# A change to a kernel

A Trainium2 kernel in raw Bass. Each change is traced through the code before it is run; then its result is given, and at the end why.

## The inputs

From the reference program:

~~~python
kernel_name = 'mk_perceiver_d1_seqx_r2_09b28c'
~~~

The reference program's inputs, by name, type and shape:

~~~text
x: float32 [8, 128, 512]
ctx_1024: float32 [8, 2048, 512]
L0_xattn_Wq: float32 [512, 512]
L0_xattn_Wk: float32 [512, 512]
L0_xattn_Wv: float32 [512, 512]
L0_xattn_Wo: float32 [512, 512]
L0_xattn_bo: float32 [512]
L0_attn_wq: float32 [512, 1024]
L0_attn_wk_down: float32 [512, 64]
L0_attn_wv_down: float32 [512, 64]
L0_attn_wk_up: float32 [32, 128]
L0_attn_wv_up: float32 [32, 128]
L0_attn_wo: float32 [1024, 512]
L0_ffn_Wg: float32 [512, 8]
L0_ffn_Wu: float32 [8, 512, 1024]
L0_ffn_Wd: float32 [8, 1024, 512]
L0_ffn_W1: float32 [512, 1024]
L0_ffn_W2: float32 [1024, 512]
~~~

## The kernel

This version passes the check below. Parts that the changes do not touch are left out, as marked.

~~~python
from contextlib import ExitStack
import concourse.bass as bass
from concourse import mybir
F32 = mybir.dt.float32
F32R = mybir.dt.float32r
U32 = mybir.dt.uint32
ALU = mybir.AluOpType
ACT = mybir.ActivationFunctionType
AX_X = mybir.AxisListType.X
P = 128
EPS = 1e-5
B, T, D = 8, 128, 512
# ... lines 13 to 16 left out
E, F = 8, 1024
MAX_TILES = B * T // P + (2 * B * T - E) // P + E
ROWS = MAX_TILES + 2
DC = D // P
# ... lines 21 to 26 left out
AHEAD = 1
CH = 8
def weight_chunk(up, down, i):
    if i < DC:
        return up[:, i, :]
    return down[:, 2 * (i - DC):2 * (i - DC) + 2, :].rearrange("p f n -> p (f n)")
def weight_source(up_ap, down_ap, i):
    if i < DC:
        return up_ap[i * P:(i + 1) * P, :]
    return down_ap[2 * (i - DC) * P:2 * (i - DC + 1) * P, :].rearrange("(f p) n -> p f n", p=P)
def raw_chunk(raw_u, raw_d, i):
    if i < DC:
        return raw_u[:, i, :]
    return raw_d[:, 2 * (i - DC):2 * (i - DC) + 2, :]
def cross_attention(nc, x_ap, ctx_ap, wq_ap, wk_ap, wv_ap, wxo_ap, q_dram, o_dram, rows_dram, wxo, wxo_in):
    with ExitStack() as ctx:
        def sb(name, shape, dt):
            return ctx.enter_context(nc.sbuf_tensor(name, shape, dt))
        def sem(name):
            return ctx.enter_context(nc.semaphore(name))
        wk = sb("wk", [P, 2, DC, D], F32R)
        wv = sb("wv", [P, 2, DC, D], F32R)
# ... lines 49 to 52 left out
        vt = sb("vt", [P, MT, D], F32)
        qa = sb("qa", [P, XH, T], F32R)
        qb = sb("qb", [P, XH, T], F32R)
# ... lines 56 to 59 left out
        one = sb("one", [P, 1], F32)
# ... lines 61 to 69 left out
        x_all = probs[:, :, :].rearrange("p a (b d) -> p (a b) d", d=D)
# ... lines 71 to 73 left out
        zero = pT_flat[:, 1, M - D:M]
# ... lines 75 to 104 left out
        raw_in = [sem("raw_in0"), sem("raw_in1")]
        hi_done = sem("hi_done")
# ... lines 107 to 127 left out
        HT = HB * T
# ... lines 129 to 133 left out
        def _(sp):
            def load_ctx(b, k, slot):
                sp.dma_start(stage[:, slot], ctx_ap[bass.ds(b, 1), k // 2, :, 2 * (k % 2):2 * (k % 2) + 2, :]
                             .rearrange("o p c m -> (o p) c m")).then_inc(raw_in[slot], 16)
            def load_weight(raw, ap, i, count):
                sp.dma_start(raw[:, 2 * i:2 * i + 2, :], ap[2 * i * P:(2 * i + 2) * P, :].rearrange("(c p) n -> p c n", p=P)) \
# ... lines 140 to 145 left out
            sp.dma_start(x_all[:, 0:HB], x_ap[0:HB].rearrange("b t d -> t b d")).then_inc(x_in[0], 16)
            for k in range(2, 4):
                sp.wait_ge(first_split, k - 1)
                load_ctx(0, k, k % 2)
            sp.dma_start(wq, wq_ap.rearrange("(c p) n -> p c n", p=P)).then_inc(wq_in, 16)
            sp.dma_start(x_all[:, HB:B], x_ap[HB:B].rearrange("b t d -> t b d")).then_inc(x_in[1], 16)
            for k in range(4, LB):
                sp.wait_ge(split_done, k - 1)
                load_ctx(0, k, k % 2)
            sp.wait_ge(zero_ok, 1)
            for n in range(B * T // P, ROWS):
                sp.dma_start(rows_dram[n], zero).then_inc(zeroed, 16)
            sp.dma_start(wxo[:, :, :], wxo_ap.rearrange("(c p) n -> p c n", p=P)).then_inc(wxo_in, 16)
            with sp.Fori(1, B) as b:
                for k in range(LB):
                    sp.wait_ge(split_done, b * LB + (k - 1))
                    load_ctx(b, k, k % 2)
            sp.wait_ge(zeroed, 16 * (ROWS - B * T // P))
            sp.wait_ge(wxo_in, 16)
        @block.gpsimd
        def _(pool):
            for count in (s_done, exp_done, pT_even, pT_odd, r_copied, on_done, o_stored):
                pool.sem_inc(count, AHEAD)
            pool.sem_inc(split_done, 2)
            pool.memset(one[:, :], 1.0).then_inc(ident_ok, 1)
# ... lines 171 to 173 left out
            pool.affine_select(out=ident[:, :], in_=ident[:, :], compare_op=ALU.not_equal, fill=1.0, base=0,
                               pattern=[[-1, P]], channel_multiplier=1).then_inc(ident_ok, 1)
            pool.wait_ge(ident_ok, 4)
            def split(hi, lo, raw, done, before):
                nc.gpsimd.tensor_tensor(hi, raw, one[:, 0:1].unsqueeze(2).broadcast_to([P, 2, QT]),
                                        ALU.mult).then_inc(hi_done, 1)
                pool.wait_ge(hi_done, before + 1)
                nc.gpsimd.tensor_tensor(lo, raw, hi, ALU.subtract).then_inc(done, 1)
            def split_ctx(b, k):
# ... lines 183 to 185 left out
                pool.wait_ge(raw_in[k % 2], b * (16 * LB // 2) + 16 * (k // 2 + 1))
# ... lines 187 to 203 left out
            with pool.Fori(1, B) as b:
# ... lines 205 to 207 left out
        def _(pe):
# ... lines 209 to 241 left out
            def batch(b, opening):
                def scores(h):
                    for j in range(4):
                        if h == 0:
                            pe.wait_ge(k_lo, b * (NQ * PAIRS) + ((NQ - 1) * PAIRS + j + 1))
                        else:
                            pe.wait_ge(exp_done, AHEAD + b * (2 * XH) + (2 * (h - 1) + j // 2 + 1))
# ... lines 249 to 253 left out
                pe.wait_ge(exp_done, AHEAD + b * (2 * XH))
# ... lines 255 to 286 left out
                def transposes(h):
                    e = h % 2
                    for j in range(4):
                        if j % 2 == 0:
                            pe.wait_ge(exp_done, AHEAD + b * (2 * XH) + (2 * h + j // 2 + 1))
# ... lines 292 to 294 left out
                        elif n == 2:
                            pe.wait_ge(r_copied, b + AHEAD)
                        else:
                            h3, j3 = (n - 3) // 4, (n - 3) % 4
                            pe.wait_ge((pT_even, pT_odd)[h3 % 2], AHEAD + b * MT + (4 * (h3 // 2) + j3 + 1))
# ... lines 300 to 303 left out
                def values(p, part):
                    if p == 0 and part == 0:
                        pe.wait_ge(on_done, AHEAD + b)
                        pe.wait_ge(v_copied, (b + 1) * MT)
                    pe.wait_ge(pT_even, AHEAD + b * MT + (4 * p + 2 * (part + 1)))
                    pe.wait_ge(pT_odd, AHEAD + b * MT + (4 * p + 2 * (part + 1)))
# ... lines 310 to 335 left out
            with pe.Fori(1, B) as b:
                batch(b, False)
        @block.scalar
        def _(act):
            act.sem_inc(proj_done, 2 * GQ)
            for i in range(2):
# ... lines 342 to 344 left out
                act.wait_ge(raw_in[i], 16)
# ... lines 346 to 357 left out
            def load_queries(b):
                for w, dst in enumerate((qa, qb)):
                    d = dst[:, :, :].bitcast(F32).rearrange("p (h e) t -> p h e t", e=2)
                    for e in range(2):
                        for to in range(2):
                            act.dma_start(d[to * XD:(to + 1) * XD, :, e, :],
                                          q_dram[w, :, e * XD:(e + 1) * XD, bass.ds(b * T, T)]
                                          .rearrange("h p t -> p h t")).then_inc(q_in, 16)
            def batch(b, opening):
# ... lines 367 to 372 left out
                if not opening:
                    act.wait_ge(s_done, AHEAD + b * (2 * XH))
# ... lines 375 to 401 left out
                if opening:
                    act.wait_ge(zeroed, 16 * (ROWS - B * T // P))
# ... lines 404 to 409 left out
                act.wait_ge(on_done, AHEAD + b + 1)
                act.dma_start(o_dram[bass.ds(b, 1)].rearrange("o p h t -> (o p) h t"), on[:, :, :]) \
                    .then_inc(o_stored, 16)
            batch(0, True)
            with act.Fori(1, B) as b:
                batch(b, False)
            act.wait_ge(o_stored, AHEAD + 16 * B)
        @block.vector
        def _(dve):
# ... lines 419 to 426 left out
            def statistics(half):
# ... lines 428 to 436 left out
                nc.vector.tensor_scalar(rstd[:, half * HB:(half + 1) * HB], mv[:, half * HB:(half + 1) * HB, 1], EPS,
                                        None, ALU.add).then_inc(bn_done, 1)
            def normalise(half):
                dve.wait_ge(rstd_done, half + 1)
                for n in range(half * HB, (half + 1) * HB):
                    nc.vector.tensor_scalar(x_all[:, n, :], x_all[:, n, :], mv[:, n, 0:1], rstd[:, n:n + 1],
                                            ALU.subtract, ALU.mult).then_inc(xn_done, 1)
            def copy_xT(n):
# ... lines 445 to 448 left out
                nc.vector.tensor_copy(xnT[:, :, i * T:(i + 1) * T], spare[i % 2].rearrange("p (c t) -> p c t", c=DC)) \
# ... lines 450 to 455 left out
            def batch(b, opening):
# ... lines 457 to 481 left out
                def maxes(h):
                    for j in range(2):
                        dve.wait_ge(s_done, AHEAD + b * (2 * XH) + (2 * h + j + 1))
# ... lines 485 to 487 left out
                    nc.vector.tensor_scalar(nmax[:, h:h + 1], smax[:, h, 0:1], smax[:, h, 1:2], -X_SCALE,
                                            ALU.max, ALU.mult).then_inc(nmax_done, 1)
# ... lines 490 to 497 left out
                dve.wait_ge(exp_done, AHEAD + (b + 1) * (2 * XH))
                nc.vector.tensor_tensor(rtot[:, :], rsum[:, :, 0], rsum[:, :, 1], ALU.add).then_inc(sum_done, 1)
# ... lines 500 to 502 left out
                dve.wait_ge(o_stored, AHEAD + b * 16)
# ... lines 504 to 507 left out
                dve.wait_ge(r_copied, b + (AHEAD + 1))
                nc.vector.tensor_tensor(on[:, :, :], ps_o[:, :, :], on[:, :, :], ALU.mult).then_inc(on_done, 1)
            batch(0, True)
            with dve.Fori(1, B) as b:
                batch(b, False)
def self_attention(nc, x_ap, bo_ap, wxo, wxo_in, wq_ap, wkd_ap, wvd_ap, wku_ap, wvu_ap, wo_ap, wg_ap, up_ap, down_ap,
                   o_dram, rows_dram, x2, xn3, logits, raw_u, raw_d, hu, hd, raw_in, hi_done, one):
    with ExitStack() as ctx:
        def sb(name, shape, dt=F32):
            return ctx.enter_context(nc.sbuf_tensor(name, shape, dt))
        def sem(name):
            return ctx.enter_context(nc.semaphore(name))
# ... lines 520 to 522 left out
        wo = sb("wo2", [P, SH, D])
# ... lines 524 to 528 left out
        wqlT = sb("wqlT", [P, SKV, D])
        wql = sb("wql", [P, DC, SKV, RL])
        wol = sb("wol", [P, SKV, D])
        wg = sb("wg", [P, DC, E])
        bo = sb("bo", [P, D])
# ... lines 534 to 538 left out
        hold = sb("hold", [P, 1])
        o_in = sb("o_in", [P, B, PAIRS, P])
        xnT = sb("xnT", [P, B, DC, T])
        qlT = sb("qlT", [P, SKV, B * T])
        vl = sb("vl", [P, B, SKV * LAT])
        sm = sb("sm", [P, 2, SKV, REP, T])
        pT = sb("pT2", [P, SKV, REP, T])
        uT = sb("uT", [P, SKV, T])
# ... lines 547 to 554 left out
        wqT = qlT[:, :, :].rearrange("p g (a n) -> p (g a) n", n=D)
# ... lines 556 to 614 left out
        def copy(ins, name):
            ins.then_inc(copied[PLACE[name][0]], 1)
# ... lines 617 to 622 left out
        consts = sem("consts")
# ... lines 624 to 640 left out
        def _(sp):
            sp.dma_start(bo[:, :], bo_ap.rearrange("(a n) -> a n", a=1).broadcast_to([P, D])).then_inc(bo_in, 16)
            for i, ap in enumerate((wku_ap, wvu_ap)):
                sp.dma_start(wup[:, i, :], ap).then_inc(wup_in, 16)
            sp.wait_ge(x_got[1], 16)
            sp.dma_start(wq[:, :, :], wq_ap.rearrange("(c p) n -> p c n", p=P)).then_inc(wq_in, 16)
            for w, ap in ((wkd, wkd_ap), (wvd, wvd_ap)):
                sp.dma_start(w[:, :, :], ap.rearrange("(c p) n -> p c n", p=P)).then_inc(wkv_in, 16)
            sp.dma_start(wo[:, :, :], wo_ap.rearrange("(c p) n -> p c n", p=P)).then_inc(wo_in, 16)
            sp.dma_start(wg[:, :, :], wg_ap.rearrange("(c p) n -> p c n", p=P)).then_inc(wg_in, 16)
            for i in range(CH):
                sp.dma_start(raw_chunk(raw_u, raw_d, i), weight_source(up_ap[0], down_ap[0], i)) \
                    .then_inc(raw_in[i], 16)
            sp.wait_ge(xn_done, 2 * B)
            sp.dma_start(rows_dram[0:B].rearrange("s t d -> t s d"), xn3[:, :, :]).then_inc(xn3_stored, 16)
            sp.wait_ge(xn3_stored, 16)
            for i in range(CH):
                sp.wait_ge(raw_in[i], 16)
        @block.gpsimd
        def _(pool):
            pool.memset(mhalf[:, :], -0.5).then_inc(consts, 1)
            pool.memset(ident[:, :], 0.0).then_inc(consts, 1)
            pool.memset(mask[:, :], 0.0).then_inc(consts, 1)
            pool.memset(one[:, :], 1.0).then_inc(one_set, 1)
            pool.wait_ge(consts, 3)
            pool.affine_select(out=ident[:, :], in_=ident[:, :], compare_op=ALU.not_equal, fill=1.0, base=0,
                               pattern=[[-1, P]], channel_multiplier=1).then_inc(consts, 1)
            pool.affine_select(out=mask[:, :], in_=mask[:, :], compare_op=ALU.is_ge, fill=-(2.0 ** 100), base=0,
                               pattern=[[-1, P]], channel_multiplier=1).then_inc(consts, 1)
            pool.wait_ge(bo_in, 16)
            for s in range(B):
                pool.wait_ge(x_got[s // HB], 16)
                nc.gpsimd.tensor_tensor(x2[:, s, :], x2[:, s, :], bo[:, :], ALU.add).then_inc(xb_done, 1)
# ... lines 674 to 678 left out
            for s in range(B):
# ... lines 680 to 683 left out
                pool.wait_ge(raw_in[s], 16)
                nc.gpsimd.tensor_tensor(weight_chunk(hu, hd, s), weight_chunk(raw_u, raw_d, s),
                                        one[:, 0:1].broadcast_to([P, F]), ALU.mult).then_inc(hi_done, 1)
        @block.tensor
        def _(pe):
# ... lines 689 to 696 left out
            def cross_out(s):
# ... lines 698 to 700 left out
                fill(accumulate(bank(name), [(o_in[:, s, p, :], wxo[:, p, :]) for p in range(PAIRS)]), name)
            def turn_norm(name, s, wait):
                await_empty(pe, name)
                pe.wait_ge(xn_done, wait)
                transpose_all(name, [xn3[:, s, c * P:(c + 1) * P] for c in range(DC)])
# ... lines 706 to 756 left out
            def scores(s):
                half = s // HB
                for g in range(SKV):
# ... lines 760 to 765 left out
                    fill(nc.tensor.matmul(bank(name), qlT[:, g, s * T:(s + 1) * T], kl[:, s % HB, g, :],
                                          start=False, stop=True), name)
            def attend(s):
# ... lines 769 to 774 left out
                for g in range(SKV):
                    await_copied(pe, f"pT{s}{g}")
                    for r in range(REP):
                        mm = nc.tensor.matmul(bank(f"u{s}")[r * LAT:(r + 1) * LAT, g * T:(g + 1) * T],
# ... lines 779 to 785 left out
            def gate(s):
                await_empty(pe, f"lg{s}")
                await_copied(pe, f"x3T{s}")
                fill(accumulate(bank(f"lg{s}")[:, 0:E], [(x3T[:, s % 2, c, :], wg[:, c, :]) for c in range(DC)]),
# ... lines 790 to 793 left out
            pe.wait_ge(consts, 5)
# ... lines 795 to 847 left out
        def _(act):
# ... lines 849 to 858 left out
            def spread_keys(half, g):
                name = f"kl{half}{g}"
                await_filled(act, name)
                for r in range(REP):
                    rows = slice(r * LAT, (r + 1) * LAT)
                    ins = nc.scalar.activation(kl[rows, :, g, r * T:(r + 1) * T],
                                               bank(name)[rows, :].rearrange("p (s t) -> p s t", s=HB), ACT.Copy)
                copy(ins, name)
            def exps(s):
                par = s % 2
                for g in range(SKV):
                    act.wait_ge(nmx_done, s * SKV + (g + 1))
                    for r in range(REP):
                        ins = nc.scalar.activation(sm[:, par, g, r, :], bank(f"sc{s}{g}")[:, r * T:(r + 1) * T],
                                                   ACT.Exp, bias=nmx[:, par, g, r:r + 1], scale=S_SCALE,
                                                   accum_out=sums[:, par, g, r:r + 1])
                    copy(ins, f"sc{s}{g}")
            for n, (a, b) in enumerate(((0, 1), (1, HB), (HB, B))):
                act.dma_start(o_in[:, a:b], o_dram[a:b].rearrange("s p h t -> p s h t")).then_inc(o_got[n], 16)
                if n < 2:
                    seqs = slice(n * HB, (n + 1) * HB)
                    act.dma_start(x2[:, seqs, :], x_ap[seqs].rearrange("s t d -> t s d")).then_inc(x_got[n], 16)
            act.wait_ge(consts, 5)
# ... lines 882 to 906 left out
            for g in range(SKV):
                take(f"ql0{g}", qlT[:, g, 0:HB * T])
            exps(0)
            exps(1)
            for s in range(B):
# ... lines 912 to 914 left out
                if s == 2:
                    for g in range(SKV):
                        take(f"ql1{g}", qlT[:, g, HB * T:B * T])
# ... lines 918 to 927 left out
        def _(dve):
            steps = [0]
            def link(ins):
                steps[0] += 1
                ins.then_inc(dve_step, 1)
                dve.wait_ge(dve_step, steps[0])
# ... lines 934 to 943 left out
            def add(name, s):
                par = s % 2
                await_filled(dve, name)
                copy(nc.vector.tensor_tensor(x2[:, s, :], bank(name), x2[:, s, :], ALU.add), name)
                await_copied(dve, name)
                nc.vector.memset(hold[:, :], 0.0)
                link(nc.vector.bn_stats(stats[:, par, :], x2[:, s, :]))
                nc.vector.memset(hold[:, :], 0.0)
                link(nc.vector.bn_aggr(mv[:, par, :], stats[:, par, :]))
                nc.vector.tensor_scalar(rstd[:, par, :], mv[:, par, 1:2], EPS, None, ALU.add).then_inc(var_done, 1)
            def norm(s, n):
                par = s % 2
                dve.wait_ge(rstd_done, n + 1)
                nc.vector.tensor_scalar(xn3[:, s, :], x2[:, s, :], mv[:, par, 0:1], rstd[:, par, :], ALU.subtract,
                                        ALU.mult).then_inc(xn_done, 1)
            def maxes(s):
                par = s % 2
                for g in range(SKV):
                    await_filled(dve, f"sc{s}{g}")
                    link(nc.vector.tensor_reduce(mx[:, par, g, :], bank(f"sc{s}{g}")
                                                 .rearrange("p (r t) -> p r t", r=REP), AX_X, ALU.max))
                    nc.vector.tensor_scalar(nmx[:, par, g, :], mx[:, par, g, :], -S_SCALE, None, ALU.mult) \
                        .then_inc(nmx_done, 1)
            def normalise(s):
                par = s % 2
                for g in range(SKV):
                    await_copied(dve, f"sc{s}{g}")
                    link(nc.vector.reciprocal(inv[:, par, g, :], sums[:, par, g, :]))
                    t = sm[:, par, g]
                    nc.vector.tensor_tensor(t, t, inv[:, par, g, :].unsqueeze(2).broadcast_to([P, REP, T]),
                                            ALU.mult).then_inc(p_done, 1)
            for s in range(B):
                dve.wait_ge(xb_done, s + 1)
                add(f"out{s}", s)
                if s:
                    norm(s - 1, s - 1)
            norm(B - 1, B - 1)
            maxes(0)
            maxes(1)
            normalise(0)
            for s in range(B):
                take(f"pT{s}1", pT[:, 1])
                take(f"u{s}", uT[:, :, :])
                if s + 1 < B:
                    normalise(s + 1)
                add(f"wo{s}", s)
                if s == 2:
                    norm(s, B + s)
                if s + 2 < B:
                    maxes(s + 2)
                if s != 2:
                    norm(s, B + s)
                if s >= HB:
                    await_filled(dve, f"lg{s - HB}")
                    copy(nc.vector.tensor_copy(logits[:, s - HB, :], bank(f"lg{s - HB}")[:, 0:E]), f"lg{s - HB}")
# ... lines 999 to 1005 stand in the diff
        def sem(name):
            return ctx.enter_context(nc.semaphore(name))
        FC = F // P
        NT = B * T // P
        NH = F // 512
        hu = [hu0, sb("hu1", [P, DC, F], F32R)]
        hd = [hd0, sb("hd1", [P, FC, D], F32R)]
        lu = [sb(f"lu{i}", [P, DC, F], F32R) for i in range(2)]
        ld = [sb(f"ld{i}", [P, FC, D], F32R) for i in range(2)]
        ident = sb("ident3", [P, P])
        before = sb("before", [P, P])
        ones = sb("ones3", [P, P])
        row, y, g = room[:, 0, :], room[:, 1, :], room[:, 2:4, :]
        rowT_h = sb("rowT_h", [P, DC, P], F32R)
# ... lines 1020 to 1027 stand in the diff
        lmax = sb("lmax", [P, NT])
        den = sb("den", [P, NT])
        rden = sb("rden3", [P, NT])
        top = sb("top", [P, NT, 8])
        index = sb("index", [P, NT, 8], U32)
        index_f = sb("index_f", [P, NT, 2])
        weight = sb("weight", [P, NT, 2])
        hit = sb("hit", [P, 2, NT, E])
        both = sb("both", [P, NT, E])
        rank = sb("rank", [P, NT, E])
        earlier = sb("earlier", [P, NT + 1, E])
        full = sb("full", [P, E, NT - 1])
        n_tiles = sb("n_tiles", [P, E])
        first = sb("first", [P, E + 1])
        first_i = sb("first_i", [P, E + 1], U32)
        slot = sb("slot", [P, 2, NT])
        slot_i = sb("slot_i", [P, 2, NT], U32)
        up_ps = ctx.enter_context(nc.psum_tensor("up_ps", [P, NH, 512], F32))
        gT_ps = ctx.enter_context(nc.psum_tensor("gT_ps", [P, NH, 4, P], F32))
        down_ps = ctx.enter_context(nc.psum_tensor("down_ps", [P, D], F32))
        rowT_ps = ctx.enter_context(nc.psum_tensor("rowT_ps", [P, DC, P], F32))
        rank_ps = ctx.enter_context(nc.psum_tensor("rank_ps", [P, NT, E], F32, ))
        total_ps = ctx.enter_context(nc.psum_tensor("total_ps", [P, 512], F32))
        consts = sem("consts3")
        route = sem("route")
        e_done = sem("e_done")
        hits_done = sem("hits_done")
        counted = sem("counted")
        slots_done = sem("slots_done")
        firsts_done = sem("firsts_done")
        rows_sent = sem("rows_sent")
        row_in = sem("row_in")
        rowT_done = sem("rowT_done")
        rowTh_done = sem("rowTh_done")
        rowTl_done = sem("rowTl_done")
        up_done = sem("up_done")
        gelu_done = sem("gelu_done")
        gT_done = sem("gT_done")
        gTh_done = sem("gTh_done")
        gTl_done = sem("gTl_done")
# ... lines 1068 to 1076 stand in the diff
            lo = eng.value_load(first_i[0:1, bass.ds(e, 1)], min_val=NT, max_val=MAX_TILES)
            hi = eng.value_load(first_i[0:1, bass.ds(e + 1, 1)], min_val=NT + 1, max_val=MAX_TILES)
            return lo, hi
        @block.sync
        def _(sp):
            def load_raw(s):
                for i in range(CH):
# ... lines 1084 to 1116 stand in the diff
                    pool.indirect_dma_start(
# ... lines 1118 to 1137 stand in the diff
                pe.wait_ge(row_in, n * 16 + 16)
                pe.wait_ge(rowTh_done, n + AHEAD)
                pe.wait_ge(rowTl_done, n + AHEAD)
                for c in range(DC):
                    mm = nc.tensor.transpose(rowT_ps[:, c, :], row[:, c * P:(c + 1) * P], ident[:, :])
                mm.then_inc(rowT_done, 1)
            def turn_hidden(t, n):
                pe.wait_ge(gelu_done, t * 2 + (n + 1))
                pe.wait_ge(gTl_done, t * 2 + (n + 2 * AHEAD - 1))
                for i in range(4):
                    mm = nc.tensor.transpose(gT_ps[:, n, i, :], g[:, n, i * P:(i + 1) * P], ident[:, :])
                mm.then_inc(gT_done, 1)
            def tile(t, par, chunks):
                wu, wd, ru, rd = hu[par], hd[par], lu[par], ld[par]
                pe.wait_ge(hi_done, chunks + DC)
                for n in range(NH):
                    cols = slice(n * 512, (n + 1) * 512)
                    if n == 0:
                        pe.wait_ge(rowTh_done, t + (AHEAD + 1))
                    for c in range(DC):
                        nc.tensor.matmul(up_ps[:, n, :], rowT_h[:, c, :], wu[:, c, cols], start=(c == 0), stop=False)
                    if n == 0:
                        pe.wait_ge(rowTl_done, t + (AHEAD + 1))
                    for c in range(DC):
                        nc.tensor.matmul(up_ps[:, n, :], rowT_l[:, c, :], wu[:, c, cols], start=False, stop=False)
                for n in range(NH):
                    cols = slice(n * 512, (n + 1) * 512)
                    for c in range(DC):
                        if n == 0:
                            pe.wait_ge(lo_done, chunks + (c + 1))
                        mm = nc.tensor.matmul(up_ps[:, n, :], rowT_h[:, c, :], ru[:, c, cols], start=False,
                                              stop=(c == DC - 1))
                    mm.then_inc(up_done, 1)
                turn_hidden(t, 0)
                turn(t + 1)
                turn_hidden(t, 1)
                pe.wait_ge(hi_done, chunks + CH)
                pe.wait_ge(y_copied, t + AHEAD)
                for f in range(FC):
                    if f % 4 == 0:
                        pe.wait_ge(gTh_done, t * 2 + (f // 4 + 1))
                    nc.tensor.matmul(down_ps[:, :], gT_h[:, f, :], wd[:, f, :], start=(f == 0), stop=False)
                for f in range(FC):
                    if f % 4 == 0:
                        pe.wait_ge(gTl_done, t * 2 + (f // 4 + 2 * AHEAD + 1))
                    nc.tensor.matmul(down_ps[:, :], gT_l[:, f, :], wd[:, f, :], start=False, stop=False)
                for f in range(FC):
                    if f % 2 == 0:
# ... lines 1186 to 1192 stand in the diff
            pe.wait_ge(hits_done, 1)
            nc.tensor.matmul(rank_ps[:, :, :], before[:, :], both[:, :, :], start=True, stop=True)
            nc.tensor.matmul(total_ps[:, 0:NT * E], ones[:, :], both[:, :, :], start=True, stop=True) \
                .then_inc(counted, 1)
            with pe.Fori(2, NT) as t:
                tile(t, 0, 0)
            pe.wait_ge(firsts_done, 1)
            with pe.Fori(0, E // 2) as j:
                for k in range(2):
                    with pe.Fori(*bounds(pe, j * 2 + k)) as t:
                        tile(t, 1 - k, j * (2 * CH) + CH * (k + 1))
        @block.scalar
        def _(act):
            def load_row(n):
                act.dma_start(row[:, :], rows_dram[bass.ds(n, 1)].rearrange("o p d -> (o p) d")).then_inc(row_in, 16)
# ... lines 1208 to 1216 stand in the diff
                    if i == DC and first is not None:
                        act.wait_ge(down_done, first)
                    nc.scalar.activation(weight_chunk(hu[s % 2], hd[s % 2], i), weight_chunk(raw_u, raw_d, i), ACT.Copy) \
                        .then_inc(hi_done, 1)
            def tile(t, before_load=None):
                for n in range(NH):
                    act.wait_ge(up_done, t * 2 + (n + 1))
                    nc.scalar.activation(g[:, n, :], up_ps[:, n, :], ACT.Gelu).then_inc(gelu_done, 1)
                for n in range(NH):
                    act.wait_ge(gT_done, t * 2 + (n + 1))
                    nc.scalar.activation(gT_h[:, 4 * n:4 * n + 4, :], gT_ps[:, n], ACT.Copy).then_inc(gTh_done, 1)
                round_row(t + 1)
                if before_load:
                    before_load()
                load_row(t + 2)
            act.sem_inc(rowTh_done, AHEAD)
            act.dma_start(row[:, :], rows_dram[0]).then_inc(row_in, 16)
            round_row(0)
            load_row(1)
            act.wait_ge(route, 2)
            nc.scalar.activation(probs[:, :, :], probs[:, :, :], ACT.Exp).then_inc(e_done, 1)
            for t in range(2):
                tile(t)
            round_weights(1, None)
            with act.Fori(2, NT - 2) as t:
                tile(t)
            tile(NT - 2, lambda: act.wait_ge(rows_sent, 16 * 2 * NT))
            tile(NT - 1)
            act.wait_ge(firsts_done, 1)
            for e in range(E):
# ... lines 1247 to 1255 stand in the diff
            def link(ins):
                steps[0] += 1
                ins.then_inc(route, 1)
                dve.wait_ge(route, steps[0])
            def row_rest(n):
                dve.wait_ge(rowTh_done, n + (AHEAD + 1))
                nc.vector.tensor_tensor(rowT_l[:, :, :], rowT_ps[:, :, :], rowT_h[:, :, :], ALU.subtract) \
                    .then_inc(rowTl_done, 1)
            def hidden_rest(t):
                for n in range(NH):
                    dve.wait_ge(gTh_done, t * 2 + (n + 1))
                    nc.vector.tensor_tensor(gT_l[:, 4 * n:4 * n + 4, :], gT_ps[:, n], gT_h[:, 4 * n:4 * n + 4, :],
                                            ALU.subtract).then_inc(gTl_done, 1)
            def add_shared(t):
                dve.wait_ge(down_done, t + 1)
                x2t = x2[:, bass.ds(t, 1), :].rearrange("p o d -> p (o d)")
                nc.vector.tensor_tensor(x2t, down_ps[:, :], x2t, ALU.add).then_inc(y_copied, 1)
            def spread(ap):
                return ap.unsqueeze(2).broadcast_to([P, NT, E])
            dve.sem_inc(rowTl_done, AHEAD)
            dve.sem_inc(gTl_done, 2 * AHEAD)
            dve.sem_inc(y_copied, AHEAD)
# ... lines 1278 to 1284 stand in the diff
                                        weight_chunk(hu[0], hd[0], i), ALU.subtract).then_inc(lo_done, 1)
            hidden_rest(0)
            row_rest(1)
            add_shared(0)
            dve.wait_ge(e_done, 1)
            link(nc.vector.tensor_reduce(den[:, :], probs[:, :, :], AX_X, ALU.add))
            link(nc.vector.reciprocal(rden[:, :], den[:, :]))
            link(nc.vector.tensor_tensor(probs[:, :, :], probs[:, :, :], spread(rden[:, :]), ALU.mult))
            for t in range(NT):
                last = nc.vector.max(top[:, t, :], probs[:, t, :])
            link(last)
            for t in range(NT):
# ... lines 1297 to 1303 stand in the diff
            nc.vector.tensor_tensor(both[:, :, :], hit[:, 0], hit[:, 1], ALU.add).then_inc(hits_done, 1)
            link(nc.vector.tensor_tensor(den[:, :], top[:, :, 0], top[:, :, 1], ALU.add))
# ... lines 1306 to 1311 stand in the diff
            row_rest(2)
            add_shared(1)
            dve.wait_ge(counted, 1)
            for t in range(NT):
                link(nc.vector.tensor_tensor(earlier[:, t + 1, :], total_ps[:, t * E:(t + 1) * E], earlier[:, t, :],
                                             ALU.add))
            link(nc.vector.tensor_tensor(full[:, :, :], earlier[:, NT, :].unsqueeze(2).broadcast_to([P, E, NT - 1]),
                                         thr[:, :].unsqueeze(1).broadcast_to([P, E, NT - 1]), ALU.is_gt))
            link(nc.vector.tensor_reduce(n_tiles[:, :], full[:, :, :], AX_X, ALU.add))
            for e in range(E):
                link(nc.vector.tensor_scalar(first[:, e + 1:e + 2], n_tiles[:, e:e + 1], first[:, e:e + 1], 1.0,
                                             ALU.add, ALU.add))
            nc.vector.tensor_copy(first_i[:, :], first[:, :]).then_inc(firsts_done, 1)
            link(nc.vector.tensor_tensor(rank[:, :, :], rank_ps[:, :, :], earlier[:, 0:NT, :], ALU.add))
            link(nc.vector.scalar_tensor_tensor(out=rank[:, :, :], in0=first[:, 0:E].unsqueeze(1)
                                                .broadcast_to([P, NT, E]), scalar=float(P), in1=rank[:, :, :],
                                                op0=ALU.mult, op1=ALU.add))
            for k in range(2):
                link(nc.vector.tensor_tensor(hit[:, k], hit[:, k], rank[:, :, :], ALU.mult))
                link(nc.vector.tensor_reduce(slot[:, k, :], hit[:, k], AX_X, ALU.add))
            nc.vector.tensor_copy(slot_i[:, :, :], slot[:, :, :]).then_inc(slots_done, 1)
            with dve.Fori(2, NT) as t:
                hidden_rest(t)
                row_rest(t + 1)
                add_shared(t)
            dve.wait_ge(firsts_done, 1)
            with dve.Fori(0, E) as e:
                with dve.Fori(*bounds(dve, e)) as t:
# ... lines 1340 to 1357 stand in the diff
        wxo_in = ctx.enter_context(nc.semaphore("wxo_in"))
        cross_attention(nc, x, ctx_t, xq, xk, xv, xo, q_dram, o_dram, rows_dram, wxo, wxo_in)
        x2 = ctx.enter_context(nc.sbuf_tensor("x2", [P, B, D], F32))
        xn3 = ctx.enter_context(nc.sbuf_tensor("xn3", [P, B, D], F32))
        logits = ctx.enter_context(nc.sbuf_tensor("logits", [P, B, E], F32))
        raw_u = ctx.enter_context(nc.sbuf_tensor("raw_u", [P, DC, F], F32))
        raw_d = ctx.enter_context(nc.sbuf_tensor("raw_d", [P, F // P, D], F32))
        hu = ctx.enter_context(nc.sbuf_tensor("hu0", [P, DC, F], F32R))
        hd = ctx.enter_context(nc.sbuf_tensor("hd0", [P, F // P, D], F32R))
        one = ctx.enter_context(nc.sbuf_tensor("one2", [P, 1], F32))
        raw_in = [ctx.enter_context(nc.semaphore(f"raw_in_w{i}")) for i in range(CH)]
# ... lines 1369 to 1375 stand in the diff
    from concourse import mybir as _mybir
    from concourse.bass_utils import run_bass_kernel_spmd as _run
    a = {k: _np.asarray(v) for k, v in inputs.items()}
    ctx_t = a["ctx_1024"].reshape(B, NQ, QT, DC, P).transpose(0, 1, 4, 3, 2)
    laid = [
        ("x", a["x"]), ("ctx", ctx_t), ("xq", a["L0_xattn_Wq"]), ("xk", a["L0_xattn_Wk"]),
        ("xv", a["L0_xattn_Wv"]), ("xo", a["L0_xattn_Wo"]), ("xbo", a["L0_xattn_bo"]),
        ("sq", a["L0_attn_wq"]), ("skd", a["L0_attn_wk_down"]), ("svd", a["L0_attn_wv_down"]),
        ("sku", a["L0_attn_wk_up"]), ("svu", a["L0_attn_wv_up"]), ("so", a["L0_attn_wo"]),
        ("gate", a["L0_ffn_Wg"]),
        ("up", _np.concatenate([a["L0_ffn_W1"][None], a["L0_ffn_Wu"]])),
        ("down", _np.concatenate([a["L0_ffn_W2"][None], a["L0_ffn_Wd"]])),
    ]
    nc = _bacc.Bacc("TRN2", target_bir_lowering=False, num_devices=1, dynamic_dma_scratch_size=4096)
    arrays, args = {}, []
    for name, v in laid:
        v = _np.ascontiguousarray(v)
        arrays[f"in_{name}_dram"] = v
        args.append(nc.dram_tensor(f"in_{name}_dram", v.shape, _mybir.dt.from_np(v.dtype), kind="ExternalInput").ap())
    args.append(nc.dram_tensor("out_0_dram", (B, T, D), _mybir.dt.float32, kind="ExternalOutput").ap())
# ... lines 1396 to 1398 left out
~~~

## The check

Each version is built for the chip and then run in the instruction-level simulator with its race detector on. The run must end, and the outputs must be finite and agree with the reference within bounds. A version can fail by a data race, a semaphore race, a deadlock, NaN or inf, wrong values, a read of memory that it has not written, or a refusal by the build. The simulator fills memory that was never written with NaN and refuses most reads of bytes that still belong to an earlier tile. The race detector takes semaphore waits and drains, with what follows from them, as order. Queue order serves between TensorE's matmuls and transposes, except in the row-tile case below; on another engine it does not order a compute instruction's write after an earlier compute instruction's read, whatever the distance. It also counts as data races, when nothing orders them, two engines on one PSUM bank and 32-partition quadrant, reads included; two matmuls from different row tiles of one tiling mode into one bank and quadrant; and two Pool instructions in which different Q7 cores both read or both write the same 16 partitions, the cores being counted from each operand's start partition. A wait on an engine's compute instruction covers its earlier compute instructions. Most reads of SBUF or PSUM bytes last written under another tensor's name are refused, padding included.

## Change 1, to the kernel above

~~~diff
--- before.py
+++ after.py
@@ -999,7 +999,7 @@
             for s in range(4, B):
                 await_filled(dve, f"lg{s}")
                 copy(nc.vector.tensor_copy(logits[:, s, :], bank(f"lg{s}")[:, 0:E]), f"lg{s}")
-def experts(nc, room, up_ap, down_ap, out_ap, rows_dram, x2, xn3, logits, raw_u, raw_d, hu0, hd0, raw_in, hi_done, one):
+def experts(nc, room, up_ap, down_ap, out_ap, rows_dram, meta_dram, x2, xn3, logits, raw_u, raw_d, hu0, hd0, raw_in, hi_done, one):
     with ExitStack() as ctx:
         def sb(name, shape, dt=F32):
             return ctx.enter_context(nc.sbuf_tensor(name, shape, dt))
@@ -1020,8 +1020,12 @@
         rowT_l = sb("rowT_l", [P, DC, P], F32R)
         gT_h = sb("gT_h", [P, FC, P], F32R)
         gT_l = sb("gT_l", [P, FC, P], F32R)
-        picked = [xn3, raw_u[:, :, :].rearrange("p c (h d) -> p (c h) d", d=D)]
-        hold = sb("hold3", [P, 1])
+        token = sb("token", [P, NT])
+        tags = sb("tags", [P, 2, NT, 2])
+        pad = sb("pad", [P, MAX_TILES, 2])
+        hold = sb("hold3", [P, MAX_TILES + 1])
+        target = sb("target", [P, 1], U32)
+        tag = sb("tag", [P, MAX_TILES + 1, 2])
         iota = sb("iota", [P, E])
         thr = sb("thr", [P, NT - 1])
         probs = sb("probs3", [P, NT, E])
@@ -1068,9 +1072,10 @@
         down_done = sem("down_done")
         lo_done = sem("lo_done")
         y_copied = sem("y_copied")
-        y_stored = sem("y_stored")
-        got = [sem(f"got{t}") for t in range(NT)]
-        mixed = sem("mixed")
+        tags_set = sem("tags_set")
+        padded = sem("padded")
+        tags_in = sem("tags_in")
+        added = sem("added")
         out_stored = sem("out_stored")
         block = ctx.enter_context(nc.Block())
         def bounds(eng, e):
@@ -1084,33 +1089,53 @@
                     sp.wait_ge(lo_done, CH * (s - 1) + i + 1)
                     sp.dma_start(raw_chunk(raw_u, raw_d, i), weight_source(up_ap[s], down_ap[s], i)) \
                         .then_inc(raw_in[i], 16)
-            for s in range(1, E + 1):
+            def store_out(t):
+                sp.wait_ge(y_copied, t + (AHEAD + 1))
+                sp.dma_start(out_ap[t], x2[:, t, :]).then_inc(out_stored, 16)
+            sp.wait_ge(tags_set, 1)
+            sp.dma_start(meta_dram.rearrange("(p r) w -> p r w", p=P), pad[:, :, :]).then_inc(padded, 16)
+            load_raw(1)
+            for t in range(NT - 2):
+                store_out(t)
+            load_raw(2)
+            for t in range(NT - 2, NT):
+                store_out(t)
+            sp.wait_ge(added, 16 * 2 * NT)
+            sp.dma_start(tag[:, 0:MAX_TILES, :], meta_dram.rearrange("(r p) w -> p r w", p=P)).then_inc(tags_in, 16)
+            for s in range(3, E + 1):
                 load_raw(s)
-            for t in range(NT):
-                sp.wait_ge(mixed, 2 * (t + 1))
-                sp.dma_start(out_ap[t], x2[:, t, :]).then_inc(out_stored, 16)
             sp.wait_ge(out_stored, 16 * NT)
         @block.gpsimd
         def _(pool):
-            pool.sem_inc(y_stored, 16 * (NT - 1))
             pool.memset(ident[:, :], 0.0).then_inc(consts, 1)
             pool.memset(before[:, :], 0.0).then_inc(consts, 1)
             pool.memset(ones[:, :], 1.0).then_inc(consts, 1)
             pool.memset(hold[:, :], 0.0).then_inc(consts, 1)
+            pool.iota(token[:, :], pattern=[[P, NT]], base=0, channel_multiplier=1,
+                      allow_small_or_imprecise_dtypes=True).then_inc(consts, 1)
             pool.iota(iota[:, :], pattern=[[1, E]], base=0, channel_multiplier=0,
                       allow_small_or_imprecise_dtypes=True).then_inc(consts, 1)
             pool.iota(thr[:, :], pattern=[[P, NT - 1]], base=P, channel_multiplier=0,
                       allow_small_or_imprecise_dtypes=True).then_inc(consts, 1)
-            pool.wait_ge(consts, 6)
+            pool.wait_ge(consts, 7)
             pool.affine_select(out=ident[:, :], in_=ident[:, :], compare_op=ALU.not_equal, fill=1.0, base=0,
                                pattern=[[-1, P]], channel_multiplier=1).then_inc(consts, 1)
             pool.affine_select(out=before[:, :], in_=before[:, :], compare_op=ALU.is_ge, fill=1.0, base=0,
                                pattern=[[-1, P]], channel_multiplier=1).then_inc(consts, 1)
-            def weights_rest(s):
-                for i in range(CH):
+            def weights_rest(s, chunks):
+                for i in chunks:
                     pool.wait_ge(hi_done, s * CH + (i + 1))
                     nc.gpsimd.tensor_tensor(weight_chunk(lu[s % 2], ld[s % 2], i), weight_chunk(raw_u, raw_d, i),
                                             weight_chunk(hu[s % 2], hd[s % 2], i), ALU.subtract).then_inc(lo_done, 1)
+            def add_rows(t):
+                pool.wait_ge(y_copied, t + (AHEAD + 1))
+                nc.gpsimd.tensor_tensor(hold[:, bass.ds(t, 1)], hold[:, 0:1], hold[:, 0:1], ALU.add)
+                pool.indirect_dma_start(
+                    out=out_ap.rearrange("b t d -> (b t) d"),
+                    out_offset=bass.IndirectOffsetOnAxis(
+                        ap=target[:, :], axis=0),
+                    in_=y[:, :], in_offset=None, bounds_check=B * T - 1, oob_is_err=False,
+                    compute_op=ALU.add).then_inc(added, 16)
             pool.wait_ge(slots_done, 1)
             for t in range(NT):
                 for k in range(2):
@@ -1118,20 +1143,31 @@
                         out=rows_dram.rearrange("n p d -> (n p) d"),
                         out_offset=bass.IndirectOffsetOnAxis(ap=slot_i[:, k, t:t + 1], axis=0),
                         in_=xn3[:, t, :], in_offset=None).then_inc(rows_sent, 16)
-            for s in range(1, E + 1):
-                weights_rest(s)
-            pool.wait_ge(lo_done, CH * (E + 1))
-            pool.wait_ge(rows_sent, 16 * 2 * NT)
-            end = pool.value_load(first_i[0:1, E:E + 1], min_val=NT, max_val=MAX_TILES)
-            pool.wait_ge(row_in, end * 16 + 32)
-            pool.wait_ge(y_stored, end * 16)
-            nc.gpsimd.tensor_tensor(hold[:, :], hold[:, :], hold[:, :], ALU.add)
+            weights_rest(1, range(CH))
+            pool.wait_ge(tags_set, 2)
+            pool.wait_ge(padded, 16)
             for t in range(NT):
                 for k in range(2):
                     pool.indirect_dma_start(
-                        out=picked[k][:, t, :], out_offset=None,
-                        in_=rows_dram.rearrange("n p d -> (n p) d"),
-                        in_offset=bass.IndirectOffsetOnAxis(ap=slot_i[:, k, t:t + 1], axis=0)).then_inc(got[t], 16)
+                        out=meta_dram, out_offset=bass.IndirectOffsetOnAxis(ap=slot_i[:, k, t:t + 1], axis=0),
+                        in_=tags[:, k, t, :], in_offset=None).then_inc(added, 16)
+            pool.wait_ge(firsts_done, 1)
+            pool.wait_ge(tags_in, 16)
+            pool.wait_ge(out_stored, 16 * NT)
+            for e in range(E):
+                lo, hi = bounds(pool, e)
+                if e + 2 <= E:
+                    weights_rest(e + 2, range(DC))
+                add_rows(lo)
+                if e + 2 <= E:
+                    weights_rest(e + 2, range(DC, CH))
+                with pool.Fori(lo + 1, hi) as t:
+                    add_rows(t)
+            end = pool.value_load(first_i[0:1, E:E + 1], min_val=NT, max_val=MAX_TILES)
+            pool.wait_ge(row_in, end * 16 + 32)
+            pool.wait_ge(rows_sent, 16 * 2 * NT)
+            pool.wait_ge(added, end * 16 + NT * 16)
+            nc.gpsimd.tensor_tensor(hold[:, 1:2], hold[:, 0:1], hold[:, 0:1], ALU.add)
         @block.tensor
         def _(pe):
             def turn(n):
@@ -1186,7 +1222,7 @@
                         pe.wait_ge(lo_done, chunks + (DC + f // 2 + 1))
                     mm = nc.tensor.matmul(down_ps[:, :], gT_h[:, f, :], rd[:, f, :], start=False, stop=(f == FC - 1))
                 mm.then_inc(down_done, 1)
-            pe.wait_ge(consts, 8)
+            pe.wait_ge(consts, 9)
             turn(0)
             tile(0, 0, 0)
             tile(1, 0, 0)
@@ -1208,9 +1244,6 @@
             def round_row(n):
                 act.wait_ge(rowT_done, n + 1)
                 nc.scalar.activation(rowT_h[:, :, :], rowT_ps[:, :, :], ACT.Copy).then_inc(rowTh_done, 1)
-            def store(t):
-                act.wait_ge(y_copied, t + (AHEAD + 1))
-                act.dma_start(rows_dram[bass.ds(t, 1)].rearrange("o p d -> (o p) d"), y[:, :]).then_inc(y_stored, 16)
             def round_weights(s, first):
                 for i in range(CH):
                     act.wait_ge(raw_in[i], 16 * (s + 1))
@@ -1247,9 +1280,7 @@
                 if e + 2 <= E:
                     round_weights(e + 2, act.value_load(first_i[0:1, e:e + 1], min_val=NT, max_val=MAX_TILES))
                 with act.Fori(*bounds(act, e)) as t:
-                    store(t - 1)
                     tile(t)
-            store(act.value_load(first_i[0:1, E:E + 1], min_val=NT, max_val=MAX_TILES) - 1)
         @block.vector
         def _(dve):
             steps = [0]
@@ -1278,7 +1309,8 @@
             row_rest(0)
             link(nc.vector.tensor_reduce(lmax[:, :], logits[:, :, :], AX_X, ALU.max))
             link(nc.vector.tensor_tensor(probs[:, :, :], logits[:, :, :], spread(lmax[:, :]), ALU.subtract))
-            nc.vector.memset(y[:, :], 0.0)
+            nc.vector.memset(pad[:, :, 1:2], 0.0)
+            nc.vector.memset(pad[:, :, 0:1].bitcast(U32), B * T).then_inc(tags_set, 1)
             for i in range(CH):
                 dve.wait_ge(hi_done, i + 1)
                 nc.vector.tensor_tensor(weight_chunk(lu[0], ld[0], i), weight_chunk(raw_u, raw_d, i),
@@ -1297,7 +1329,7 @@
                 last = nc.vector.max_index(index[:, t, :], top[:, t, :], probs[:, t, :])
             link(last)
             link(nc.vector.tensor_copy(index_f[:, :, :], index[:, :, 0:2]))
-            dve.wait_ge(consts, 8)
+            dve.wait_ge(consts, 9)
             for k in range(2):
                 link(nc.vector.tensor_tensor(hit[:, k], iota[:, :].unsqueeze(1).broadcast_to([P, NT, E]),
                                              index_f[:, :, k:k + 1].broadcast_to([P, NT, E]), ALU.is_equal))
@@ -1306,6 +1338,10 @@
             link(nc.vector.reciprocal(rden[:, :], den[:, :]))
             link(nc.vector.tensor_tensor(weight[:, :, :], top[:, :, 0:2], rden[:, :].unsqueeze(2)
                                          .broadcast_to([P, NT, 2]), ALU.mult))
+            for k in range(2):
+                link(nc.vector.tensor_copy(tags[:, k, :, 0].bitcast(U32), token[:, :]))
+                ins = nc.vector.tensor_copy(tags[:, k, :, 1], weight[:, :, k])
+            ins.then_inc(tags_set, 1)
             link(nc.vector.memset(earlier[:, 0, :], 0.0))
             link(nc.vector.memset(first[:, 0:1], float(NT)))
             hidden_rest(1)
@@ -1340,18 +1376,15 @@
                     hidden_rest(t)
                     row_rest(t + 1)
                     dve.wait_ge(down_done, t + 1)
-                    dve.wait_ge(y_stored, t * 16)
-                    nc.vector.tensor_copy(y[:, :], down_ps[:, :]).then_inc(y_copied, 1)
-            for t in range(NT):
-                dve.wait_ge(got[t], 32)
-                for k in range(2):
-                    nc.vector.scalar_tensor_tensor(out=x2[:, t, :], in0=picked[k][:, t, :], scalar=weight[:, t, k:k + 1],
-                                                   in1=x2[:, t, :], op0=ALU.mult, op1=ALU.add).then_inc(mixed, 1)
-                    if k == 0:
-                        dve.wait_ge(mixed, 2 * t + 1)
+                    dve.wait_ge(added, t * 16 + NT * 16)
+                    dve.wait_ge(tags_in, 16)
+                    nc.vector.tensor_copy(target[:, :], tag[:, bass.ds(t, 1), 0:1].rearrange("p o w -> p (o w)").bitcast(U32))
+                    nc.vector.tensor_scalar(y[:, :], down_ps[:, :], tag[:, bass.ds(t, 1), 1:2].rearrange("p o w -> p (o w)"),
+                                            None, ALU.mult).then_inc(y_copied, 1)
 def perceiver_block(nc, x, ctx_t, xq, xk, xv, xo, xbo, sq, skd, svd, sku, svu, so, gate, up, down, out):
     q_dram = nc.dram_tensor("q_scratch", (2, PAIRS, P, B * T), F32, kind="Internal").ap()
     o_dram = nc.dram_tensor("o_scratch", (B, P, PAIRS, T), F32, kind="Internal").ap()
+    meta_dram = nc.dram_tensor("meta_scratch", (MAX_TILES * P, 2), F32, kind="Internal").ap()
     rows_dram = nc.dram_tensor("rows_scratch", (ROWS, P, D), F32, kind="Internal").ap()
     with ExitStack() as ctx:
         wxo = ctx.enter_context(nc.sbuf_tensor("wxo", [P, PAIRS, D], F32))
@@ -1369,7 +1402,7 @@
         hi_done = ctx.enter_context(nc.semaphore("hi_done_w"))
         self_attention(nc, x, xbo, wxo, wxo_in, sq, skd, svd, sku, svu, so, gate, up, down, o_dram, rows_dram,
                        x2, xn3, logits, raw_u, raw_d, hu, hd, raw_in, hi_done, one)
-        experts(nc, wxo, up, down, out, rows_dram, x2, xn3, logits, raw_u, raw_d, hu, hd, raw_in, hi_done, one)
+        experts(nc, wxo, up, down, out, rows_dram, meta_dram, x2, xn3, logits, raw_u, raw_d, hu, hd, raw_in, hi_done, one)
 def kernel(**inputs):
     import numpy as _np
     import concourse.bacc as _bacc
~~~

### Trace

1. Hunks in order.
- `experts` gains `meta_dram`.
- `picked` goes. New SBUF tensors are `token`, `tags`, `pad`, `target` and `tag`, and `hold` widens to `MAX_TILES + 1`.
- `y_stored`, `got` and `mixed` go. `tags_set`, `padded`, `tags_in` and `added` are new.
- SP pads `meta_dram`, stores `x2` to `out_ap` early, and loads `tag` after `added`.
- Pool gains one iota (`consts` 7, then 9), a chunked `weights_rest`, and `add_rows`, an accumulating scatter of `y` into `out_ap` by `target`.
- Pool scatters `tags` into `meta_dram`, runs the expert loop, then the final waits.
- PE waits for `consts` 9.
- ACT loses `store` and its waits on `y_copied`.
- DVE memsets `pad`, waits for `consts` 9, fills `tags`, and in the expert loop writes `target` and the weighted `y`.
- `meta_dram` is declared and passed.

2. Constants. `NT` = 8, `CH` = 8, `DC` = 4, and `MAX_TILES` = 8 + 2040 // 128 + 8 = 8 + 15 + 8 = 31. `meta_dram` holds 3968 rows of 2. Expert tiles run from t = 8 to `end` − 1. SBUF growth is about 248 + 256 + 128 + 128 + 36 bytes per partition, which is small.

3. `consts`. Four memsets and three iotas give 7, and two selects give 9. The waits at 7 and 9 agree. DVE reads `token` after `dve.wait_ge(consts, 9)`, which covers the iota.

4. `tags_set`, `padded`. Only DVE increments `tags_set`. It reaches 1 on the second `pad` memset, which covers the first, and 2 on the last `tags` copy. The two memsets write disjoint columns. SP reads `pad` after 1. Pool reads `tags` after 2 and writes `meta_dram` after `padded` 16, so padding precedes the scatter. `weight` is linked before the copies read it. Every row of `meta_dram` is written by the pad, so `tag[:, 0:31]` gets defined bytes, and column 31 is never read because t ≤ 30.

5. `added`, first phase. Sixteen tag scatters of 16 give 256, and SP waits for `16 * 2 * NT` = 256. Can an `add_rows` increment fill that count early? Pool waits for `tags_in` 16 before its loop, and `tags_in` follows SP's wait, so only the tag scatters reach 256. Slots are distinct per (token, k), so the scatters touch different rows.

6. `added`, loop. DVE waits for `t * 16 + 128`. At t = 8 that is 256, at t = 9 it is 272 (`add_rows(8)` landed), and at t = 20 it is 448 = 256 + 12 · 16 (tiles 8 to 19). `add_rows(t)` waits for `y_copied` ≥ t + 2. The preset 1 plus eight `add_shared` give 9, and tile 8 gives 10 = 8 + 2. So `add_rows(t)` follows DVE's tile t, which follows completion of `add_rows(t − 1)`. One accumulating DMA is in flight at a time, and that also orders the rewrite of `y` and `target` after the previous scatter read them. The final wait `end * 16 + 128` equals 256 + 16 · (`end` − 8), the full count.

7. `target` against Pool's read. The copy into `target` has no increment, but the following `tensor_scalar` increments `y_copied`, and a wait on an engine's compute instruction covers its earlier compute instructions. The two DVE instructions share no written bytes. The U32 to U32 copy carries values up to 1024, exact in fp32. Both follow `dve.wait_ge(tags_in, 16)`.

8. `out_ap`. `store_out(t)` waits for `y_copied` ≥ t + 2, which `add_shared(t)` gives, and nothing writes `x2` afterwards. Pool waits for `out_stored` 128 before the first accumulate. The Trainium skill, "DMA: Bandwidth & Descriptors", requires unique destination indices within one scatter. A token picks two different experts, so it appears at most once per tile. Pad rows all carry 1024, above `bounds_check` 1023, with `oob_is_err=False`, and are meant to be dropped. Their `y` is 0 times a finite value, since `rows_dram` rows from tile 8 up were zeroed. With the removed stores, those rows are written only by the zeroing and the `rows_sent` scatters.

9. Cycle through SP? SP runs `load_raw(1)` (needs `lo_done` 1 to 8 from DVE), stores 0 to 5, then `load_raw(2)`, needing `lo_done` 9 to 16 from `weights_rest(1)`. That needs `hi_done` 9 to 16 from `round_weights(1, None)`, which ACT runs after tile 1 and which needs only `load_raw(1)`. SP then does stores 6 and 7 (DVE's loop to t = 7, which needs no later SP work) and waits for `added` 256, which Pool supplies after `weights_rest(1)`. Each wait is met by work issued earlier.

10. Cycle through the expert loop? At e = 0 Pool runs `weights_rest(2, 0..3)`, needing `hi_done` 17 to 20. ACT gives these in `round_weights(2, 8)` once `load_raw(2)` lands. Chunk 4 waits for `down_done` 8, the last shared tile. `add_rows(8)` needs PE's tile 8 with `chunks` = 8, `hi_done` 16 and `lo_done` 16, all given. At e = 1, `round_weights(3, first[1])` needs `load_raw(3)`, which needs `lo_done` 17 to 24, given in Pool's e = 0 before its `Fori`. Pool's `Fori` needs the tiles of expert 0, which ACT runs before `round_weights(3)`. `add_rows(lo_1)` needs ACT's tile `lo_1`, which follows all of `round_weights(3)`. That needs only `raw_in` and `down_done` ≥ `first[1]`, not Pool's chunks 4 to 7 of s = 3. At e = 6, s = 8 is the last set, and e = 7 skips it. Every expert has at least one tile, from the added 1.0, so `lo` < `hi` holds.

11. Removed ACT waits. `store` waited on `y_copied`. Did ACT's write of `hu[s % 2]` lean on it? `round_weights(e + 2)` overwrites the set that expert e − 1 used. Up chunks follow ACT's wait `gT_done` of the previous tile, later on PE than that tile's up matmuls. Down chunks wait for `down_done` ≥ `first[e]`. Pool's `lu`/`ld` writes follow those through `hi_done`. Raw reloads still wait on `lo_done`. The removed `memset(y)` is unneeded, since DVE writes `y` whole before the first scatter.

12. `hold`. Pool writes column t (8 to 30) in `add_rows`, and column 1 at the end, reading column 0, which was written by the memset that `consts` 7 covers. The dynamic `bass.ds(t, 1)` names a different column each trip. The same cores serve the same partitions in each instruction, all operands starting at partition 0.

13. Legality. Accumulation during DMA is a GpSimd feature, and the scatter is issued there with F32 on both sides. The `tensor_scalar` has one PSUM input and an SBUF pointer scalar at a register offset. The `tag` load makes 3968 runs of 8 bytes over 16 engines, far below 65,535 each. The definition of `bounds` and the builder's handling of `pool.Fori(lo + 1, hi)` are not fully printed.

14. Weighing. No certain fault was found in counts, cycles or coverage. The riskiest new access is the read-modify-write of `out_ap` by successive scatters, together with the reuse of `target` and `y`. `dve.wait_ge(added, t * 16 + NT * 16)` and `pool.wait_ge(out_stored, 16 * NT)` close it. Residual risk lies in build checks on the new dynamic operands and in Pool's register use. The forecast is a pass.

Verdict before the run: it passes the check (chance of passing: 66 in 100).

### Result

The version passed the check.

## Why change 1 passed

A near version failed with a data race:

~~~text
RaceCondition: Single-core race (core 0)
READ(hold3) without proper synchronization with prior op WRITE(hold3) which is Pool instruction #233, but this READ is only synchronized with Pool instructions through #212.
Prior Instruction I-4766 :  PL TensorTensor wait:S[y_copied]>=R[Pool_tmp_4763] out=[dt.float32@hold3_set:[[1, 128], [1, 1]]] in=[dt.float32@hold3_set:[[1, 128], [1, 1]], dt.float32@hold3_set:[[1, 128], [1, 1]]] op=AluOpType.add 
Current Instruction I-4788 :  PL TensorTensor wait:S[y_copied]>=R[Pool_tmp_4785] out=[dt.float32@hold3_set:[[1, 128], [1, 1]]] in=[dt.float32@hold3_set:[[1, 128], [1, 1]], dt.float32@hold3_set:[[1, 128], [1, 1]]] op=AluOpType.add 
~~~

From that version to this one:

~~~diff
--- before.py
+++ after.py
@@ -1024,5 +1024,5 @@
         tags = sb("tags", [P, 2, NT, 2])
         pad = sb("pad", [P, MAX_TILES, 2])
-        hold = sb("hold3", [P, 1])
+        hold = sb("hold3", [P, MAX_TILES + 1])
         target = sb("target", [P, 1], U32)
         tag = sb("tag", [P, MAX_TILES + 1, 2])
@@ -1130,5 +1130,5 @@
             def add_rows(t):
                 pool.wait_ge(y_copied, t + (AHEAD + 1))
-                nc.gpsimd.tensor_tensor(hold[:, :], hold[:, :], hold[:, :], ALU.add)
+                nc.gpsimd.tensor_tensor(hold[:, bass.ds(t, 1)], hold[:, 0:1], hold[:, 0:1], ALU.add)
                 pool.indirect_dma_start(
                     out=out_ap.rearrange("b t d -> (b t) d"),
@@ -1168,5 +1168,5 @@
             pool.wait_ge(rows_sent, 16 * 2 * NT)
             pool.wait_ge(added, end * 16 + NT * 16)
-            nc.gpsimd.tensor_tensor(hold[:, :], hold[:, :], hold[:, :], ALU.add)
+            nc.gpsimd.tensor_tensor(hold[:, 1:2], hold[:, 0:1], hold[:, 0:1], ALU.add)
         @block.tensor
         def _(pe):
~~~

The weakest place is the filler `tensor_tensor` on `hold` in `add_rows`, which Pool runs once per expert tile. Among the tiles of one expert, no Pool wait covers one filler before the next. The wait on `y_copied` follows from `added`, which the DMA increments, not the compute instruction.

The deciding rule comes from the message: queue order on Pool does not order a read after an earlier Pool write. In the near version `hold` was `[P, 1]` and each filler read and wrote `hold[:, :]`. I-4788 read what I-4766 (Pool instruction #233) wrote, while synchronized only through #212. Both wait on `y_copied`, and Pool's only wait on `y_copied` is in `add_rows`, so both are `add_rows` fillers.

This version removes the overlap. `hold` is `[P, MAX_TILES + 1]`, 32 columns. Each filler reads only `hold[:, 0:1]`, written once by the memset that `pool.wait_ge(consts, 7)` covers. It writes `hold[:, bass.ds(t, 1)]`, with t from 8 to at most 30 and no t repeated. The last filler writes `hold[:, 1:2]`.

The earlier passing kernel also had `tensor_tensor(hold[:, :], hold[:, :], hold[:, :])`. It ran once, after `pool.wait_ge(consts, 6)`, so no second filler existed. Nothing else reads `hold`, so a stale read there would likely change no output. The chip was not run.

The trace in hindsight. One statement was false: step 13 said that `bounds` is not fully printed, but its `def` line stands in the diff and its three body lines stand in the kernel. Step 12 decided it: column 0 is only read after the covered memset, and the written columns differ. Step 14 ranked the `out_ap` accumulate as riskiest, while the near version failed on `hold`. Step 8 rested on left-out lines for the contents of `zero`, the source of the printed zeroing of `rows_dram`, and assumed index 1024 is dropped. Step 13 left the builder's handling of `pool.Fori(lo + 1, hi)` unsettled. The pass settles these for the build and, on this run's inputs, for the simulator, along with SBUF space, the dynamic operands and Pool's register use. The chip was not run.

To carry over. When a filler Pool instruction on a scratch tile moves into a function called once per tile, check that, with no covering wait or drain between them, no call reads or rewrites bytes an earlier call wrote, or writes bytes an earlier call read. A wait that follows only a DMA's completion did not cover the earlier compute instruction here.
